# A change to a kernel

A Trainium2 kernel in raw Bass. Each change is traced through the code before it is run; then its result is given, and at the end why.

## The inputs

From the reference program:

~~~python
kernel_name = 'mk_adj_preln_d2_adj_512_3db684'
~~~

The reference program's inputs, by name, type and shape:

~~~text
x: float32 [4096, 512]
adj: float32 [4096, 4096]
L0_gnn_W: float32 [8, 512, 64]
L0_gnn_a_origin: float32 [8, 64]
L0_gnn_a_dst: float32 [8, 64]
L1_gnn_Wks: float32 [8, 512, 64]
L1_gnn_Wqs: float32 [8, 512, 64]
L1_gnn_Wvs: float32 [8, 512, 64]
L1_gnn_Wo: float32 [8, 64, 512]
~~~

## The kernel

This version passes the check below. Parts that the changes do not touch are left out, as marked.

~~~python
import concourse.bass as bass
from concourse import mybir
from contextlib import ExitStack
F32 = mybir.dt.float32
BF16 = mybir.dt.bfloat16
FP16 = mybir.dt.float16
FP8 = mybir.dt.float8e4
U8 = mybir.dt.uint8
U16 = mybir.dt.uint16
ALU = mybir.AluOpType
ACT = mybir.ActivationFunctionType
AX = mybir.AxisListType
RMAX = bass.bass_isa.ReduceOp.max
P = 128
N = 4096
D = 512
H = 8
HD = D // H
NT = N // P
FC = D // P
PAIRS = H // 2
BLK = 512
NB = N // BLK
TB = BLK // P
CH = 4
KC = NT // CH
CW = N // CH
# ... lines 28 to 44 left out
KB = 1024
def graph_layers(nc, x, adj, w0, a_dst, wk, wq, wv, wo, out):
    ctx = ExitStack()
    with ctx:
        def sb(name, shape, dt):
            return ctx.enter_context(nc.sbuf_tensor(name, shape, dt))
        def sem(name):
            return ctx.enter_context(nc.semaphore(name))
        adjt_dram = nc.dram_tensor("adjt_dram", [NT, P, N], U8, kind="Internal").ap()
        x1_dram = nc.dram_tensor("x1_dram", [N, D], F32, kind="Internal").ap()
        w_dram = nc.dram_tensor("w_dram", [4, P, 2 * FC * D], FP16, kind="Internal").ap()
        q_dram = nc.dram_tensor("q_dram", [NB, PAIRS, P, 2 * BLK], FP16, kind="Internal").ap()
        nodes = sb("nodes", [P, NT, D], F32)
        wide = sb("wide", [P, 96 * KB // 4], F32)
        work = sb("work", [P, 45568 // 4], F32)
        def part(region, at, nbytes, dt):
            return region[:, at // 4:(at + nbytes) // 4].bitcast(dt)
        hta = part(wide, 0, 4 * KB, F32).rearrange("p (b c n) -> p b c n", b=2, c=FC)
        ha = part(wide, 4 * KB, 8 * KB, F32).rearrange("p (b n) -> p b n", b=TB)
        w0_sb = part(wide, 12 * KB, 8 * KB, F32).rearrange("p (c n) -> p c n", c=FC)
        adst = part(wide, 20 * KB, 2 * KB, F32)
        prod = part(wide, 22 * KB, 4 * KB, F32).rearrange("p (b n) -> p b n", b=2)
        wf = part(wide, 28 * KB, 32 * KB, F32).rearrange("p (m n) -> p m n", m=4)
        wsplit = part(wide, 60 * KB, 32 * KB, FP16).rearrange("p (m s n) -> p m s n", m=4, s=2)
        emx = part(wide, 0, 96 * KB, BF16).rearrange("p (t s n) -> p t s n", t=NT, s=3)
        emx_pair = part(wide, 0, 96 * KB, FP16).rearrange("p (t s n) -> p t s n", t=NT, s=3)
        tall = part(work, 38 * KB, KB, F32).rearrange("p (t h) -> p t h", t=NT)
        expt = part(work, 39 * KB, KB, F32).rearrange("p (t h) -> p t h", t=NT)
        esplit = part(work, 40 * KB, 3 * KB // 2, BF16).rearrange("p (t s h) -> p t s h", t=NT, s=3)
        esplit_pair = part(work, 40 * KB, 3 * KB // 2, FP16).rearrange("p (t s h) -> p t s h", t=NT, s=3)
        erest = part(work, 42 * KB, KB, F32).rearrange("p (t h) -> p t h", t=NT)
        adjf = part(work, 0, 16 * KB, F32).rearrange("p (c n) -> p c n", c=CH)
        edges = part(work, 16 * KB, 4 * KB, BF16).rearrange("p (b n) -> p b n", b=2)
        packed = part(work, 20 * KB, 4 * KB, U16).rearrange("p (s n) -> p s n", s=HALVES)
        turned = part(work, 24 * KB, 12 * KB, U16).rearrange("p (b g n) -> p b g n", b=AB, g=NT // 2)
        turned_bytes = part(work, 24 * KB, 12 * KB, U8).rearrange("p (b n) -> p b n", b=AB)
        adjt_bytes = part(work, 24 * KB, 12 * KB, U8).rearrange("p (b g n w) -> p b g n w", b=AB, g=NT // 2, w=2)
        adjt = part(work, 24 * KB, 12 * KB, FP8).rearrange("p (b g n w) -> p b g n w", b=AB, g=NT // 2, w=2)
        xt = part(work, 36 * KB, 4 * KB, F32).rearrange("p (b n) -> p b n", b=2)
        att0 = part(work, 42 * KB, 2 * KB, F32)
        halves = part(work, 0, 8 * KB, FP16).rearrange("p (j s n) -> p j s n", j=TB, s=2)
        wq_sb = part(work, 24 * KB, 8 * KB, FP16).rearrange("p (s c n) -> p s c n", s=2, c=FC)
        wk_sb = part(work, 8 * KB, 8 * KB, FP16).rearrange("p (s c n) -> p s c n", s=2, c=FC)
        wv_sb = part(work, 16 * KB, 8 * KB, FP16).rearrange("p (s c n) -> p s c n", s=2, c=FC)
        wo_sb = part(work, 24 * KB, 8 * KB, FP16).rearrange("p (s c n) -> p s c n", s=2, c=FC)
# ... lines 90 to 95 stand in the diff
        mask_all = part(wide, 64 * KB, 16 * KB, U8).rearrange("p (t k n) -> p t k n", t=TB, k=NT)
        mask = part(wide, 64 * KB, 16 * KB, U8).rearrange("p (t g n w) -> p t g n w", t=TB, g=NT // 2, w=2)
        qs = [part(wide, at * KB, 2 * KB, FP16).rearrange("p (s n) -> p s n", s=2) for at in (92, 94, 80, 82)]
        own_prob = [part(wide, at * KB, 4 * KB, F32).rearrange("p (h n) -> p h n", h=2) for at in (84, 88)]
        last_values = part(wide, 84 * KB, 2 * KB, F32)
        xo_last = part(wide, 88 * KB, 4 * KB, F32).rearrange("p (b n) -> p b n", b=2)
        prob = part(work, 0, PB * 4 * KB, F32).rearrange("p (b h n) -> p b h n", b=PB, h=2)
        mask_float = part(wide, 64 * KB, 16 * KB, FP8).rearrange("p (t g n w) -> p t g n w", t=TB, g=NT // 2, w=2)
        pool_sum = part(work, 16 * KB, 4 * KB, F32).rearrange("p (h n) -> p h n", h=2)
        own_sum = part(work, 20 * KB, 4 * KB, F32).rearrange("p (h n) -> p h n", h=2)
        xo = part(work, 40 * KB, 4 * KB, F32).rearrange("p (b n) -> p b n", b=2)
        ot = part(work, 32 * KB, 8 * KB, F32).rearrange("p (r n) -> p r n", r=PAIRS)
        ot_pair = part(work, 32 * KB, 8 * KB, FP16).rearrange("p (r s n) -> p r s n", r=PAIRS, s=2)
        identf = sb("identf", [P, P], F32)
        identb = sb("identb", [P, P], BF16)
        headones = sb("headones", [P, P], BF16)
        onesf = sb("onesf", [P, P], F32)
        loops = sb("loops", [P, P], U8)
        blocker = part(work, 44 * KB, 256, BF16)
        vscale = part(work, 44 * KB + 256, 128, F32)
        stats = sb("stats", [P, TB, 6], F32)
        mv = sb("mv", [P, NT, 2], F32)
        mv1 = sb("mv1", [P, 2, 2], F32)
        mva = sb("mva", [P, TB, 2], F32)
        std = sb("std", [P, NT], F32)
        rstd = sb("rstd", [P, NT], F32)
# ... lines 122 to 132 left out
        nm2_two, nm2_max = ext[0:2, 0:2], ext[0:2, 2:3]
        nm2, nm2_all = small[:, 40:42], small[:, 42:44]
        s_prod, s_root, alpha, neg_shift = (small[:, k:k + 1] for k in (44, 45, 46, 47))
        bank = [ctx.enter_context(nc.psum_tensor(f"bank{i}", [P, BLK], F32)) for i in range(6, 8)]
        score = [ctx.enter_context(nc.psum_tensor(f"score{i}", [P, 2, BLK], F32)) for i in range(SB)]
        bank = [sc[:, e, :] for sc in score for e in range(2)] + [b[:, :] for b in bank]
# ... lines 139 to 155 left out
        adj_in = [sem(f"adj_in{c}") for c in range(CH)]
        c_cast, c_pack, c_first, c_mm, c_acc = (sem(n) for n in ("c_cast", "c_pack", "c_first", "c_mm", "c_acc"))
        turned_in = [[sem(f"turned_in{b}_{s}") for s in range(HALVES)] for b in range(AB)]
        blocker_ready, flipped, own_exp = sem("blocker_ready"), sem("flipped"), sem("own_exp")
# ... lines 160 to 164 left out
        wq_in, wk_in, wv_in, wo_in = (sem(n) for n in ("wq_in", "wk_in", "wv_in", "wo_in"))
# ... lines 166 to 168 left out
        d_h, d_h_hi, d_h_lo, d_v, d_vout = (sem(n) for n in ("d_h", "d_h_hi", "d_h_lo", "d_v", "d_vout"))
        ht_in = [sem(f"ht_in{u}") for u in range(2)]
        d_qk, d_hi, d_lo, d_sq, d_nrm, d_nmax = (sem(n) for n in ("d_qk", "d_hi", "d_lo", "d_sq", "d_nrm", "d_nmax"))
        q_out = [sem(f"q_out{r}") for r in range(PAIRS)]
        d_nm2_turned, d_nm2_max, d_nm2_sent = (sem(n) for n in ("d_nm2_turned", "d_nm2_max", "d_nm2_sent"))
        pool_back = sem("pool_back")
        exp_there = sem("exp_there")
        d_nm2, d_nm2_all, d_sprod, d_root, d_shift = (sem(n) for n in ("d_nm2", "d_nm2_all", "d_sprod", "d_root", "d_shift"))
        q_in = [sem(f"q_in{r}") for r in range(PAIRS)]
        mask_in = [sem(f"mask_in{c}") for c in range(CH)]
        s_ready, s_exp, p_masked, pv_done, den_done = (sem(n) for n in ("s_ready", "s_exp", "p_masked", "pv_done", "den_done"))
# ... lines 180 to 187 left out
        PRODUCTS = [(a, b, c) for c in range(FC) for a, b in ((0, 0), (0, 1), (1, 0))]
# ... lines 189 to 201 left out
        after = {20: 0, 22: 1, 26: 2, 28: 3}
# ... lines 203 to 209 left out
        assert all(at % TOGETHER == 1 for at, (kind, k) in enumerate(ring) if kind == "scores" and k % NT in OWN)
        def projected(g, idx, s):
            if idx < PAIRS:
                return keys[:, s, idx, bass.ds(g * BLK, BLK)]
            return qst[:, idx - PAIRS, s, :]
# ... lines 215 to 218 left out
        PACK_AT = {(NB - 4 + i // 3, 1 + i % 3): i for i in range(3 * CH - 1)}
        TURN_AT = {(NB - 3, 0): (0, 0), (NB - 3, 3): (0, 1), (NB - 2, 2): (1, 0), (NB - 1, 0): (1, 1), (NB - 1, 3): (2, 0)}
        def settled(engine):
            engine.sem_inc(waits_passed, 1)
        block = ctx.enter_context(nc.Block())
        @block.sync
        def _(sp):
            for r in range(PAIRS):
                sp.sem_inc(q_out[r], 16)
            for g in range(NB):
                sp.dma_start(nodes[:, g * TB:(g + 1) * TB, :].rearrange("p (a b) d -> p a b d", b=2),
                             x[g * BLK:(g + 1) * BLK, :].rearrange("(a p b) d -> p a b d", p=P, b=2)).then_inc(x_in[min(g, 2 * AHEAD)], 16)
                if g == 0:
                    for c in range(FC):
# ... lines 233 to 235 left out
            for m, w in enumerate((wq, wk, wv, wo)):
                for c in range(FC):
# ... lines 238 to 242 left out
            def load_adj(n, c):
                sp.wait_ge(c_cast, CH * n + c + 1)
# ... lines 245 to 255 left out
            def store_x1(t):
                sp.wait_ge(c_x1, 2 + t + 1)
                sp.dma_start(x1_dram[t * P:(t + 1) * P, :], nodes[:, t, :]).then_inc(x1_out if t < EARLY else x1_last_out, 16)
            for c in range(CH):
                load_adj(0, c)
            def store_split(m):
                sp.wait_ge(w_lo, m + 1)
                sp.dma_start(w_dram[m, :, :], wsplit[:, m, :, :].rearrange("p s n -> p (s n)")).then_inc(w_out, 16)
            store_split(0)
            store_split(1)
            for c in range(CH):
                load_adj(1, c)
            store_split(2)
            store_split(3)
            for n in range(2, AB + 1):
                for c in range(CH):
                    load_adj(n, c)
            load_x(0)
            load_x(1)
            def load_split(dst, m, s):
                sp.dma_start(dst.rearrange("p s c n -> p (s c n)"), w_dram[m, :, :]).then_inc(s, 16)
            def load_projections():
                sp.wait_ge(w_out, 16 * 4)
                sp.wait_ge(c_cast, CH + CH * NT)
                load_split(wk_sb, 1, wk_in)
                for b in range(AB):
                    for h in range(HALVES):
                        sp.wait_ge(turned_in[b][h], 16 * ((NT - 1 - b) // AB + 1))
                load_split(wv_sb, 2, wv_in)
# ... lines 285 to 291 stand in the diff
                    load_projections()
                store_adjt(t)
                if t + AB + 1 < NT:
                    for c in range(CH):
                        load_adj(t + AB + 1, c)
                if t == NT - 1:
                    sp.wait_ge(c_early, 1)
                    turn_rows(0)
                store_x1(t)
                if t + 2 < NT:
                    load_x(t + 2)
            sp.wait_ge(c_mm, 2 + NT)
            for b in range(AB):
                sp.wait_ge(adjt_out[b], 16 * ((NT - 1 - b) // AB + 1))
            load_split(wq_sb, 0, wq_in)
            def store_q(g, r):
                sp.wait_ge(d_lo, 2 + g * 8 + PAIRS + r + 1)
                settled(sp)
                sp.dma_start(q_dram[bass.ds(g, 1), r, :, :].rearrange("o p n -> (o p) n"),
                             qst[:, r, :, :].rearrange("p s n -> p (s n)")).then_inc(q_out[r], 16)
            def load_q(qb, r):
                sp.wait_ge(s_ready, STEPS * qb + NT * (r + 1))
                settled(sp)
                sp.dma_start(qs[r].rearrange("p s n -> p (s n)"),
                             q_dram[bass.ds(qb, 1), r, :, :].rearrange("o p n -> (o p) n")).then_inc(q_in[r], 16)
            def load_mask(qb, c):
                sp.wait_ge(p_masked, STEPS * qb + STEPS - NT + KC * (c + 1))
                settled(sp)
                sp.dma_start(mask_all[:, :, c * KC:(c + 1) * KC, :].rearrange("p t k n -> p t (k n)"),
                             adjt_dram[bass.ds(qb * TB, TB), :, c * CW:(c + 1) * CW].rearrange("t p n -> p t n")
                             ).then_inc(mask_in[c], 16)
            for g in range(NB - 1):
                if g:
                    sp.wait_ge(d_qk, 2 + 8 * g)
                turn_rows(g + 1)
                for r in range(PAIRS):
                    store_q(g, r)
# ... lines 329 to 338 stand in the diff
            load_q(0, 2)
            load_q(0, 3)
            sp.wait_ge(d_qk, 2 + 8 * NB)
            load_split(wo_sb, 3, wo_in)
            def load_block(qb):
                load_q(qb, 0)
                load_q(qb, 1)
                load_q(qb, 2)
                for c in range(CH - 1):
                    load_mask(qb, c)
                load_q(qb, 3)
                load_mask(qb, CH - 1)
            def load_x1(qb, r):
                sp.wait_ge(out_stored[r % 2], 16 * (2 * qb + r // 2 + 1))
                settled(sp)
                sp.dma_start(xo[:, r % 2, :], x1_dram[bass.ds(qb * BLK + r * P, P), :]).then_inc(xo_in[r % 2], 16)
            def store_out(qb, r):
                sp.wait_ge(out_ready, TB * qb + r + 1)
                settled(sp)
                sp.dma_start(out_rows[bass.ds(qb * (TB // 2) + r // 2, 1), r % 2, :, :].rearrange("o p d -> (o p) d"), xo[:, r % 2, :]).then_inc(out_stored[r % 2], 16)
            def finish_block(qb):
                load_x1(qb, 0)
                load_x1(qb, 1)
                store_out(qb, 0)
                load_x1(qb, 2)
# ... lines 364 to 386 left out
        def _(pool):
            nc.gpsimd.memset(identf[:, :], 0.0).then_inc(zeroed, 1)
            nc.gpsimd.memset(identb[:, :], 0.0).then_inc(zeroed, 1)
            nc.gpsimd.memset(onesf[:, :], 1.0).then_inc(consts_ready, 1)
            nc.gpsimd.memset(eps_c, EPS).then_inc(consts_ready, 1)
            nc.gpsimd.memset(esplit[:, :, 2, :], 0.0).then_inc(e_zero, 1)
            nc.gpsimd.memset(vscale[:, :], 1.0).then_inc(zeroed, 1)
            pool.wait_ge(zeroed, 3)
            for kt in OWN:
                nc.gpsimd.memset(vscale[:, kt:kt + 1], float(EDGE_BYTE)).then_inc(consts_ready, 1)
            for m in (identf, identb):
# ... lines 398 to 407 left out
            def low_rows(g):
                for j in range(TB):
# ... lines 410 to 412 left out
                    settled(pool)
                    nc.gpsimd.tensor_tensor(halves[:, j, 1, :], hd[:, j % 2, :], halves[:, j, 0, :], ALU.subtract).then_inc(d_h_lo, 1)
            def squares(g):
                for idx in range(8):
                    pool.wait_ge(d_hi, g * 8 + idx + 1)
                    pool.wait_ge(d_nrm, g * 8 + idx + 1)
                    high = projected(g, idx, 0)
                    nc.gpsimd.tensor_tensor(sq[:, idx % 2, :], high, high, ALU.mult).then_inc(d_sq, 1)
# ... lines 421 to 428 left out
            for qb in range(NB):
                for r in range(PAIRS):
                    pair = PAIRS * qb + r
                    for n in range(1, len(SHARED)):
                        k = r * NT + SHARED[n]
                        pool.wait_ge(p_masked, STEPS * (qb + 1) + k + 1)
                        if n == 1:
                            pool.wait_ge(sums_joined, pair + 1)
                            nc.gpsimd.tensor_tensor(pool_sum, prob[:, (shared_place(k) - 1) % PB, :, :],
                                                    prob[:, shared_place(k) % PB, :, :], ALU.add).then_inc(pool_added, 1)
                        else:
                            pool.wait_ge(pool_added, POOL_ADDS * (pair + 1) + n - 1)
                            nc.gpsimd.tensor_tensor(pool_sum, pool_sum, prob[:, shared_place(k) % PB, :, :], ALU.add).then_inc(pool_added, 1)
        @block.scalar
        def _(act):
            act.wait_ge(consts_ready, CONSTS)
            act.sem_inc(a_mx, 2)
            def std_a(g):
                act.wait_ge(aggr_done, TB * (g + 1))
                settled(act)
                nc.scalar.activation(std[:, bass.ds(g * TB, TB)], mv[:, bass.ds(g * TB, TB), 1], ACT.Sqrt, bias=eps_c).then_inc(std_done, 1)
            def norm_a(g, j):
# ... lines 451 to 454 left out
                nc.scalar.activation(ha[:, j, :], nodes[:, bass.ds(t, 1), :].rearrange("p o d -> p (o d)"), ACT.Relu,
                                     bias=nmr[:, bass.ds(t, 1)], scale=rstd[:, bass.ds(t, 1)]).then_inc(a_h, 1)
            def block_a(g, more_stats, more, weights=(), at=None):
                if more_stats:
                    std_a(g + AHEAD)
                for j in range(TB):
# ... lines 461 to 463 left out
                    if weights:
                        m = weights[j // 2]
                        if j % 2 == 0:
                            act.wait_ge(w_scale, 1)
                            nc.scalar.activation(wf[:, m, :], wf[:, m, :], ACT.Copy, scale=wscale[:, m:m + 1]).then_inc(w_scaled, 1)
# ... lines 469 to 472 left out
                    settled(act)
                    nc.scalar.copy(nodes[:, bass.ds(t, 1), :].rearrange("p o d -> p (o d)"), bank[2 + j % 2]).then_inc(a_mx, 1)
                    if (at, j) in TURN_AT:
                        turn(*TURN_AT[at, j])
            def turn(n, h):
                b = n % AB
                act.wait_ge(c_pack, CH * n + CH // HALVES * (h + 1))
# ... lines 480 to 501 left out
            with act.If(is_wide > 0):
                nc.scalar.activation(esplit[:, :, 0, :], expt, ACT.Copy, scale=E_TOP).then_inc(e_hi, 1)
                act.wait_ge(e_rest, 1)
                nc.scalar.copy(esplit[:, :, 1, :], erest).then_inc(e_mid, 1)
                for g in range(len(GROUPS) + 1):
                    if g < len(GROUPS):
                        a, b = GROUPS[g]
                        act.wait_ge(b_val, g + 1)
                        nc.scalar.copy(emx[:, a:b, 0, :], nodes[:, a:b, :]).then_inc(b_hi, 1)
                    if g == 1:
                        turn(2, 1)
                    if g >= 1:
                        a, b = GROUPS[g - 1]
                        act.wait_ge(b_rest, g)
                        nc.scalar.copy(emx[:, a:b, 1, :], nodes[:, a:b, :]).then_inc(b_mid, 1)
            with act.Else():
                nc.scalar.activation(esplit_pair[:, :, 0, :], expt, ACT.Copy, scale=E_TOP).then_inc(e_hi, 1)
                for g, (a, b) in enumerate(GROUPS):
                    act.wait_ge(b_val, g + 1)
                    nc.scalar.copy(emx_pair[:, a:b, 0, :], nodes[:, a:b, :]).then_inc(b_hi, 1)
                    if g == 1:
                        turn(2, 1)
            for n in range(AB, NT):
                for h in range(HALVES):
                    turn(n, h)
            act.wait_ge(c_mv, EARLY)
            nc.scalar.activation(std[:, 0:EARLY], mv[:, 0:EARLY, 1], ACT.Sqrt, bias=eps_c).then_inc(std_done, 1)
            act.sem_inc(d_vout, 2)
            def norm_tile(t, j):
                row = nodes[:, bass.ds(t, 1), :].rearrange("p o d -> p (o d)")
                nc.scalar.activation(halves[:, j, 0, :], row, ACT.Relu, bias=nmr[:, bass.ds(t, 1)], scale=rstd[:, bass.ds(t, 1)]).then_inc(d_h_hi, 1)
                act.wait_ge(d_h_lo, t + 1)
                settled(act)
                nc.scalar.activation(hd[:, j % 2, :], row, ACT.Relu, bias=nmr[:, bass.ds(t, 1)], scale=rstd[:, bass.ds(t, 1)]).then_inc(d_h, 1)
            act.wait_ge(nmr_done, NB + 1)
            act.wait_ge(c_cast, CH + CH * NT)
            act.wait_ge(c_mm, 2 + NT - 2)
            act.wait_ge(adjt_out[AB - 1], 16 * (NT // AB))
            for j in range(TB):
                norm_tile(j, j)
            act.wait_ge(c_mv, NT)
# ... lines 543 to 557 stand in the diff
                        act.wait_ge(q_out[idx - PAIRS], 16 * (g + 1))
                        act.wait_ge(d_sq, g * 8 + idx - 3)
# ... lines 560 to 571 stand in the diff
                if r == 0 and not first:
                    act.wait_ge(wo_done, TB * qb)
                act.wait_ge(pv_done, PB + STEPS * qb + (r + 1) * NT)
                nc.scalar.copy(ot[:, r, :], bank[6]).then_inc(o_copied, 1)
            def attention_high(qb, r):
                act.wait_ge(divided, PAIRS * qb + r + 1)
                nc.scalar.copy(ot_pair[:, r, 0, :], bank[7]).then_inc(ot_high, 1)
            def flip(qb, kt):
                act.wait_ge(mask_in[kt // KC], 16 * (qb + 1))
                nc.scalar.activation(mask[:, :, kt // 2, :, kt % 2], mask[:, :, kt // 2, :, kt % 2], ACT.Copy, bias=float(EDGE_BYTE), scale=-1.0).then_inc(flipped, 1)
            def exps(qb, first):
                for at, (kind, k) in enumerate(ring):
                    if kind == "output":
                        continue
                    if k + LEAD in OWN:
                        flip(qb, k + LEAD)
                    act.wait_ge(s_ready, STEPS * (qb + 1) + k + 1)
                    sc = score[at % SB][:, :, :]
                    if k % NT in OWN:
                        place = own_place(k)
                        used = own_tile(place - OB)
                        if place >= OB or not first:
                            act.wait_ge(pv_done, PB + STEPS * qb + used + 1)
                        nc.scalar.activation(own_prob[place % OB], sc, ACT.Exp, bias=neg_shift, scale=alpha).then_inc(own_exp, 1)
                    nc.scalar.activation(sc, sc, ACT.Exp, bias=neg_shift, scale=alpha).then_inc(s_exp, 1)
                    if k % NT == 1 and k > NT:
# ... lines 598 to 608 left out
            nc.scalar.copy(last_values, bank[6]).then_inc(o_copied, 1)
# ... lines 610 to 614 left out
        def _(dve):
# ... lines 616 to 619 left out
            dve.sem_inc(c_cast, CH)
            dve.sem_inc(c_acc, 2)
            dve.sem_inc(c_x1, 2)
            def stats_a(g):
                for j in range(TB):
                    t = g * TB + j
                    nc.vector.bn_stats(stats[:, j, :], nodes[:, bass.ds(t, 1), :].rearrange("p o d -> p (o d)")).then_inc(stats_done, 1)
                for j in range(TB):
                    t = g * TB + j
                    dve.wait_ge(stats_done, t + 1)
                    settled(dve)
                    nc.vector.bn_aggr(mva[:, j, :], stats[:, j, :]).then_inc(mva_done, 1)
                dve.wait_ge(mva_done, TB * (g + 1))
                nc.vector.tensor_copy(mv[:, bass.ds(g * TB, TB), :], mva[:, :, :]).then_inc(aggr_done, TB)
            def factors_a(g):
                cols = bass.ds(g * TB, TB)
                dve.wait_ge(std_done, g + 1)
                settled(dve)
                nc.vector.reciprocal(rstd[:, cols], std[:, cols]).then_inc(rstd_done, 1)
                dve.wait_ge(rstd_done, g + 1)
                settled(dve)
                nc.vector.scalar_tensor_tensor(out=nmr[:, cols], in0=mv[:, cols, 0], scalar=-1.0, in1=rstd[:, cols],
                                               op0=ALU.mult, op1=ALU.mult).then_inc(nmr_done, 1)
            def copy_ha(t, j):
                dve.wait_ge(a_tr, TB + t + 1)
                dve.wait_ge(a_mm, t + 1)
                nc.vector.tensor_copy(hta[:, j % 2, :, :], bank[j % 2].rearrange("p (c n) -> p c n", c=FC)).then_inc(a_ht, 1)
            def logits_a(t, j):
                dve.wait_ge(a_mx, 2 + t + 1)
                nc.vector.tensor_tensor(prod[:, j % 2, :], nodes[:, bass.ds(t, 1), :].rearrange("p o d -> p (o d)"),
                                        adst, ALU.mult).then_inc(a_prod, 1)
                nc.vector.tensor_reduce(mabs[:, bass.ds(t, 1)], nodes[:, bass.ds(t, 1), :].rearrange("p o d -> p (o d)"),
                                        AX.X, ALU.max, apply_absolute_value=True).then_inc(a_mabs, 1)
                dve.wait_ge(a_prod, t + 1)
                nc.vector.tensor_reduce(tall[:, bass.ds(t, 1), :].rearrange("p o h -> p (o h)"),
                                        prod[:, j % 2, :].rearrange("p (h d) -> p h d", h=H), AX.X, ALU.add).then_inc(a_t, 1)
            def block_a(g, more_stats, more, weights=(), at=None):
                if more_stats:
                    stats_a(g + AHEAD)
                for j in range(TB):
# ... lines 660 to 669 left out
                    if (at, j) in PACK_AT:
                        i = PACK_AT[at, j]
                        edges_of(i // CH, i % CH)
                        if i:
                            pack((i - 1) // CH, (i - 1) % CH)
            def edges_of(n, c):
                dve.wait_ge(adj_in[c], 16 * (n + 1))
                if CH * n + c >= 2:
                    dve.wait_ge(c_pack, CH * n + c - 1)
                nc.vector.tensor_scalar(edges[:, c % 2, :], adjf[:, c, :], 0.0, float(EDGE_BYTE), ALU.is_gt, ALU.mult).then_inc(c_cast, 1)
            def pack(n, c):
                h, at = c // (CH // HALVES), c % (CH // HALVES)
                if n and at == 0:
                    dve.wait_ge(turned_in[(n - 1) % AB][h], 16 * ((n - 1) // AB + 1))
                dve.wait_ge(c_cast, CH + CH * n + c + 1)
# ... lines 685 to 687 left out
            def pack_tile(n):
                for c in range(CH):
# ... lines 690 to 692 left out
                pack(n, CH - 1)
# ... lines 694 to 705 left out
            dve.wait_ge(w_in, 16 * 4 * FC)
# ... lines 707 to 730 left out
            edges_of(2, CH - 1)
# ... lines 732 to 745 left out
            def weigh(g):
                a, b = GROUPS[g]
                v = nodes[:, a:b, :].rearrange("p t (h d) -> p (t h) d", h=H)
                e = expt[:, a:b, :].rearrange("p t (h o) -> p (t h) o", o=1).broadcast_to([P, (b - a) * H, HD])
                nc.vector.scalar_tensor_tensor(out=v, in0=v, scalar=mx_scale, in1=e, op0=ALU.mult, op1=ALU.mult).then_inc(b_val, 1)
            def rest(g, high, out, done):
                a, b = GROUPS[g]
                nc.vector.tensor_tensor(out[:, a:b, :], nodes[:, a:b, :], high[:, a:b, 0, :], ALU.subtract).then_inc(done, 1)
# ... lines 754 to 757 left out
            with dve.If(is_wide > 0):
                pack(2, CH - 2)
                pack(2, CH - 1)
# ... lines 761 to 764 left out
                for g in range(len(GROUPS) + 1):
# ... lines 766 to 769 left out
                    if g < len(GROUPS):
                        weigh(g)
                        dve.wait_ge(b_hi, g + 1)
                        rest(g, emx, nodes, b_rest)
                    if g >= 1:
                        a, b = GROUPS[g - 1]
                        dve.wait_ge(b_mid, g)
                        nc.vector.tensor_tensor(emx[:, a:b, 2, :], nodes[:, a:b, :], emx[:, a:b, 1, :], ALU.subtract).then_inc(b_low, 1)
            with dve.Else():
# ... lines 779 to 783 left out
                pack(2, CH - 2)
                pack(2, CH - 1)
# ... lines 786 to 792 left out
            nc.vector.tensor_scalar(loops[:, :], identf[:, :], float(EDGE_BYTE), None, ALU.mult).then_inc(loops_ready, 1)
# ... lines 794 to 798 left out
            def finish_tile(t):
                u = t % 2
                dve.wait_ge(c_mm, 2 + t + 1)
                nc.vector.tensor_reduce(den8, bank[AB + t % AB][:, 0:3 * H].rearrange("p (s h) -> p h s", s=3), AX.X, ALU.add).then_inc(c_den, 1)
# ... lines 803 to 807 left out
                nc.vector.tensor_tensor(att0.rearrange("p (h d) -> p h d", h=H), bank[t % AB].rearrange("p (h d) -> p h d", h=H),
# ... lines 809 to 812 left out
                row = nodes[:, t, :]
# ... lines 814 to 820 left out
            dve.sem_inc(d_lo, 2)
# ... lines 822 to 836 left out
            def norms(g, idx):
                kind = 1 if idx < PAIRS else 0
                dve.wait_ge(d_nrm, 2 + g * 8 + idx + 1)
                nc.vector.tensor_reduce(norm_max[:, bass.ds(g * 8 + kind * PAIRS + idx % PAIRS, 1)],
                                        bank[6 + idx % 2], AX.X, ALU.max).then_inc(d_nmax, 1)
            with dve.Fori(0, NB) as g:
                for idx in range(8):
                    dve.wait_ge(d_hi, g * 8 + idx + 1)
                    settled(dve)
                    nc.vector.tensor_tensor(projected(g, idx, 1), bank[4 + idx % 2], projected(g, idx, 0), ALU.subtract).then_inc(d_lo, 1)
                    if idx >= 2:
                        norms(g, idx - 2)
# ... lines 849 to 851 left out
            for kind in range(2):
                nc.vector.tensor_reduce(nm2[:, kind:kind + 1],
                                        norm_max.rearrange("p (g k r) -> p k g r", g=NB, k=2)[:, kind, :, :],
                                        AX.XY, ALU.max).then_inc(d_nm2, 1)
            nc.vector.scalar_tensor_tensor(out=alpha, in0=wmax_all[:, 0:1], scalar=1.0 / (HD ** 0.5 * W_TOP * W_TOP),
                                           in1=wmax_all[:, 1:2], op0=ALU.mult, op1=ALU.mult).then_inc(d_alpha, 1)
            dve.wait_ge(d_nm2_turned, 1)
            nc.vector.tensor_reduce(nm2_max, bank[7][0:2, 0:P], AX.X, ALU.max).then_inc(d_nm2_max, 1)
            dve.wait_ge(d_nm2_max, 1)
            nc.vector.tensor_scalar(nm2_two, identf[0:2, 0:2], nm2_max, None, ALU.mult).then_inc(d_nm2_max, 1)
            dve.wait_ge(d_nm2_sent, 1)
            nc.vector.tensor_copy(nm2_all, bank[7][:, P:P + 2]).then_inc(d_nm2_all, 1)
# ... lines 864 to 872 left out
            def add_own(qb, k, sc):
                pair = PAIRS * qb + k // NT
                if k % NT == OWN[0]:
                    dve.wait_ge(den_done, pair + 1)
# ... lines 877 to 885 left out
            def invert(qb, r, j):
                if j == 0:
                    dve.wait_ge(den_done, 1 + PAIRS * qb + r + 1)
                part_of = bank[7][:, j * P:(j + 1) * P]
                nc.vector.reciprocal(part_of, part_of).then_inc(rden_done, 1)
            def divide(qb, r):
                dve.wait_ge(rden_done, TB * (PAIRS * qb + r + 1))
                dve.wait_ge(o_copied, 1 + PAIRS * qb + r + 1)
                nc.vector.tensor_tensor(bank[7], ot[:, r, :], bank[7], ALU.mult).then_inc(divided, 1)
            def attention_low(qb, r):
                dve.wait_ge(ot_high, PAIRS * qb + r + 1)
                nc.vector.tensor_tensor(ot_pair[:, r, 1, :], bank[7], ot_pair[:, r, 0, :], ALU.subtract).then_inc(ot_done, 1)
            def add_x1(qb, r, src):
                dve.wait_ge(wo_done, TB * qb + r + 1)
                dve.wait_ge(xo_in[r % 2], 16 * (2 * qb + r // 2 + 1))
                nc.vector.scalar_tensor_tensor(out=xo[:, r % 2, :], in0=src, scalar=out_over, in1=xo[:, r % 2, :],
                                               op0=ALU.mult, op1=ALU.add).then_inc(out_ready, 1)
            def masks(qb, first):
                for at, (kind, k) in enumerate(ring):
# ... lines 905 to 936 left out
            def divide_last(j):
# ... lines 938 to 940 left out
                nc.vector.tensor_tensor(last_values[:, cols], last_values[:, cols], bank[7][:, cols], ALU.mult).then_inc(last_divided, 1)
# ... lines 942 to 946 left out
            def add_x1_last(r):
# ... lines 948 to 952 left out
                rows = xo[:, r, :] if r < 2 else xo_last[:, r - 2, :]
                nc.vector.scalar_tensor_tensor(out=rows, in0=score[r // 2][:, r % 2, :], scalar=out_over, in1=rows,
# ... lines 955 to 965 left out
        def _(pe):
# ... lines 967 to 970 left out
            pe.sem_inc(d_v, 2)
            pe.sem_inc(d_qk, 2)
            pe.sem_inc(d_nrm, 2)
            pe.sem_inc(s_ready, STEPS)
            def transpose_a(t, j):
                pe.wait_ge(a_h, t + 1)
                pe.wait_ge(a_ht, t + 1)
                for c in range(FC):
                    last = nc.tensor.transpose(bank[j % 2][:, c * P:(c + 1) * P], ha[:, j % TB, c * P:(c + 1) * P], identf[:, :])
                last.then_inc(a_tr, 1)
            def block_a(g, more):
                for j in range(TB):
# ... lines 983 to 987 left out
                    for c in range(FC):
                        last = nc.tensor.matmul(bank[2 + j % 2], hta[:, j % 2, c, :], w0_sb[:, c, :], start=c == 0, stop=c == FC - 1)
                    last.then_inc(a_mm, 1)
            transpose_a(0, 0)
            transpose_a(1, 1)
            pe.wait_ge(w0_in, 16 * FC)
# ... lines 994 to 996 left out
            def gather(t, k, first, last_k, emx_parts, e_parts, parts):
                u = t % AB
                w = adjt[:, u, k // 2, :, k % 2]
                for s in range(parts):
                    nc.tensor.matmul(bank[u], w, emx_parts[:, k, s, :], start=first and s == 0, stop=last_k and s == parts - 1)
                return nc.tensor.matmul(bank[AB + u][:, 0:3 * H], w, e_parts[:, k, :, :].rearrange("p s h -> p (s h)"),
# ... lines 1003 to 1005 left out
            def attend_three(*how):
# ... lines 1007 to 1010 left out
                for g, (a, b) in enumerate(GROUPS + [(NT, NT)]):
                    if g < len(GROUPS):
                        pe.wait_ge(b_low, g + 1)
                    for t in range(AB):
# ... lines 1015 to 1019 left out
                        for k in keys_now:
                            if k % (NT // HALVES) == 0:
                                turned_there(t, k // (NT // HALVES))
                            last = gather(t, k, k == 0, k == NT - 1, *how)
                            if k == t // 2 * 2 + 1:
                                last.then_inc(c_first, 1)
                            if k == NT - 1:
                                last.then_inc(c_mm, 1)
            UNDER = range(64 // 3, 72 // 3)
            def attend(t, *how):
                pe.wait_ge(c_acc, 2 + t - AB + 1)
                for h in range(HALVES):
                    turned_there(t, h)
                a = t // 2
                order = [2 * a, 2 * a + 1] + [k for k in range(NT) if k // 2 != a]
                if t == NT - 1:
                    order = order[:2] + list(UNDER) + [k for k in order[2:] if k not in UNDER]
                for n, k in enumerate(order):
                    last = gather(t, k, n == 0, n == NT - 1, *how)
                    if n == 1:
                        last.then_inc(c_first, 1)
                    if t == NT - 1 and n == 1 + len(UNDER):
                        last.then_inc(c_early, 1)
                last.then_inc(c_mm, 1)
            def attend_all(*how):
                attend_three(*how)
                for t in range(AB, NT):
                    attend(t, *how)
            pe.wait_ge(b_flag, 1)
            is_wide = pe.value_load(wide_range[0:1, 0:1], min_val=0, max_val=1)
            with pe.If(is_wide > 0):
                attend_all(emx, esplit, 3)
            with pe.Else():
                attend_all(emx_pair, esplit_pair, 2)
            def norm(g, idx):
# ... lines 1055 to 1102 stand in the diff
                r, kt = k // NT, k % NT
                if kt == 0:
                    pe.wait_ge(q_in[r], 16 * (qb + 1))
                for n, (ks, s) in enumerate(((0, 0), (0, 1), (1, 0))):
                    for e in range(2):
                        rows = slice(e * HD, (e + 1) * HD)
                        last = nc.tensor.matmul(score[buf][:, e, :], keys[rows, ks, r, kt * P:(kt + 1) * P],
                                                qs[r][rows, s, :], start=n == 0, stop=n == 2 and kt not in OWN)
                if kt not in OWN:
                    last.then_inc(s_ready, 1)
            def block_out(qb, k, buf):
                r, kt = k // NT, k % NT
                if r == 0:
                    pe.wait_ge(flipped, len(OWN) * qb + OWN.index(kt) + 1)
                    settled(pe)
                for e in range(2):
                    for f in range(2):
                        cols = slice(f * HD, (f + 1) * HD)
                        last = nc.tensor.matmul(score[buf][cols, e, :], blocker[:, cols], mask_float[:, :, kt // 2, :, kt % 2], start=False, stop=True)
                last.then_inc(s_ready, 1)
            def output(qb, r, buf):
                pe.wait_ge(ot_done, 1 + PAIRS * (qb + 1))
                for n, (os, ws, c) in enumerate(PRODUCTS):
                    last = nc.tensor.matmul(score[buf][:, 0, :], ot_pair[:, c, os, r * P:(r + 1) * P], wo_sb[:, ws, c, :],
                                            start=n == 0, stop=n == len(PRODUCTS) - 1)
                last.then_inc(wo_done, 1)
            def values(qb, k):
# ... lines 1130 to 1139 left out
                for e in range(2):
                    last = nc.tensor.matmul(bank[6][e * HD:(e + 1) * HD, :],
                                            nodes[:, kt, (2 * r + e) * HD:(2 * r + e + 1) * HD],
                                            p[:, e, :], start=kt == 0, stop=kt == NT - 1)
                last.then_inc(pv_done, 1)
            def denominators(qb, r):
                pe.wait_ge(ot_done, PAIRS * qb + r + 1)
                pe.wait_ge(sums_joined, 1 + PAIRS * qb + r + 1)
                for e in range(2):
                    last = nc.tensor.matmul(bank[7][e * HD:(e + 1) * HD, :], onesf[:, 0:HD], own_sum[:, e, :], start=True, stop=True)
                last.then_inc(den_done, 1)
            def slot_free(qb, first, at):
                before, k = ring[at - SB]
                if before == "scores":
                    if at >= SB or not first:
                        pe.wait_ge(p_masked, STEPS * (qb + 1 if at >= SB else qb) + k + 1)
                elif not first:
                    pe.wait_ge(out_ready, TB * (qb - 1) + k + 1)
            def place(qb, first, at):
                kind, k = ring[at]
                if kind == "scores":
                    scores(qb, k, at % SB)
                elif not first:
                    output(qb - 1, k, at % SB)
            def gather(qb, first, at):
                kind, k = ring[at]
                if kind != "scores" or at < 0 and first:
                    return
                of = qb if at >= 0 else qb - 1
                values(of, k)
                if k % NT == SUM_UP and k > NT:
# ... lines 1171 to 1188 stand in the diff
                        gather(qb, first, a)
            attention(0, True)
            pe.wait_ge(wo_in, 16)
            for qb in range(1, NB):
                attention(qb, False)
            for at in range(-TOGETHER, 0):
                values(NB - 1, ring[at][1])
            def output_last(r, pairs):
                products = [p for p in PRODUCTS if p[2] in pairs]
                for n, (os, ws, c) in enumerate(products):
                    last = nc.tensor.matmul(score[r // 2][:, r % 2, :], ot_pair[:, c, os, r * P:(r + 1) * P], wo_sb[:, ws, c, :],
                                            start=n == 0 and c == 0, stop=n == len(products) - 1 and c == PAIRS - 1)
                return last
            def denominators_last(sums, first):
                for e in range(2):
                    last = nc.tensor.matmul(bank[7][e * HD:(e + 1) * HD, :], onesf[:, 0:HD], sums[:, e, :], start=first, stop=not first)
                return last
            pe.wait_ge(p_masked, STEPS * (NB + 1))
            pe.wait_ge(out_ready, TB * (NB - 1))
            pe.wait_ge(ot_done, PAIRS * NB)
            output_last(0, range(PAIRS - 1))
            denominators_last(own_sum, True)
            output_last(1, range(PAIRS - 1))
            pe.wait_ge(pool_added, POOL_ADDS * (PAIRS * NB + 1))
            denominators_last(pool_sum, False).then_inc(den_done, 1)
            output_last(2, range(PAIRS - 1))
# ... lines 1215 to 1235 left out
~~~

## The check

Each version is built for the chip and then run in the instruction-level simulator with its race detector on. The run must end, and the outputs must be finite and agree with the reference within bounds. A version can fail by a data race, a semaphore race, a deadlock, NaN or inf, wrong values, a read of memory that it has not written, or a refusal by the build. The simulator fills memory that was never written with NaN and refuses most reads of bytes that still belong to an earlier tile.

## Change 1, to the kernel above

~~~diff
--- before.py
+++ after.py
@@ -90,6 +90,9 @@
         hd = part(work, 32 * KB, 4 * KB, F32).rearrange("p (b n) -> p b n", b=2)
         keys = part(wide, 0, 64 * KB, FP16).rearrange("p (s r n) -> p s r n", s=2, r=PAIRS)
         htd = part(wide, 64 * KB, 16 * KB, FP16).rearrange("p (b s c n) -> p b s c n", b=2, s=2, c=FC)
+        htd_last = part(work, 36 * KB, 8 * KB, FP16).rearrange("p (s c n) -> p s c n", s=2, c=FC)
+        rows_turned = [htd_last if g == NB - 1 else htd[:, g % 2, :, :, :] for g in range(NB)]
+        LAST_BANKS = (2, 3, 4, 5)
         qst = part(wide, 80 * KB, 8 * KB, FP16).rearrange("p (r s n) -> p r s n", r=PAIRS, s=2)
         sq = part(wide, 88 * KB, 2 * KB, BF16).rearrange("p (b n) -> p b n", b=2)
         norm_max = part(wide, 90 * KB, 4 * NB * 8, F32)
@@ -285,7 +288,7 @@
             def turn_rows(g):
                 for j in range(TB):
                     sp.wait_ge(d_h_lo, 2 + g * TB + j + 1)
-                    sp.dma_start(htd[:, g % 2, :, :, j * P:(j + 1) * P].rearrange("p s c n -> p (s c) n"),
+                    sp.dma_start(rows_turned[g][:, :, :, j * P:(j + 1) * P].rearrange("p s c n -> p (s c) n"),
                                  halves[:, j, :, :].rearrange("p s n -> p (s n)"), transpose=True).then_inc(ht_in[g % 2], 16)
             for t in range(NT):
                 if t == NT - 2:
@@ -329,10 +332,11 @@
             for r in range(2):
                 sp.wait_ge(q_out[r], 16 * 2)
                 load_q(0, r)
+            sp.wait_ge(d_qk, 2 + 8 * (NB - 1))
+            for c in range(CH):
+                load_mask(0, c)
             for r in range(PAIRS):
                 store_q(NB - 1, r)
-            for c in range(CH):
-                load_mask(0, c)
             sp.wait_ge(d_sq, 4 + 8 * NB)
             for r in range(PAIRS):
                 sp.wait_ge(q_out[r], 16 * (NB + 1))
@@ -543,15 +547,12 @@
             nc.scalar.activation(std[:, EARLY:NT], mv[:, EARLY:NT, 1], ACT.Sqrt, bias=eps_c).then_inc(std_done, 1)
             act.wait_ge(x1_out, 16 * EARLY)
             act.wait_ge(nmr_done, NB + 2)
-            def project(g, last):
-                for j in range(TB):
-                    t = g * TB + j
-                    act.wait_ge(d_v, 2 + t + 1)
-                    settled(act)
-                    nc.scalar.activation(nodes[:, bass.ds(t, 1), :].rearrange("p o d -> p (o d)"), bank[2 + j % 2], ACT.Copy,
-                                         scale=vscale[:, bass.ds(t, 1)]).then_inc(d_vout, 1)
-                    if not last:
-                        norm_tile(t + TB, j)
+            def values_out(t, src):
+                act.wait_ge(d_v, 2 + t + 1)
+                settled(act)
+                nc.scalar.activation(nodes[:, bass.ds(t, 1), :].rearrange("p o d -> p (o d)"), src, ACT.Copy,
+                                     scale=vscale[:, bass.ds(t, 1)]).then_inc(d_vout, 1)
+            def keys_and_queries(g):
                 for idx in range(8):
                     act.wait_ge(d_qk, 2 + g * 8 + idx + 1)
                     if idx >= PAIRS:
@@ -560,12 +561,18 @@
                     settled(act)
                     nc.scalar.copy(projected(g, idx, 0), bank[4 + idx % 2]).then_inc(d_hi, 1)
             with act.Fori(0, NB - 1) as g:
-                project(g, False)
+                for j in range(TB):
+                    values_out(g * TB + j, bank[2 + j % 2])
+                    norm_tile((g + 1) * TB + j, j)
+                keys_and_queries(g)
+            keys_and_queries(NB - 1)
             act.wait_ge(x1_last_out, 16 * TB)
-            project(NB - 1, True)
+            for j in range(TB - 1):
+                values_out((NB - 1) * TB + j, bank[LAST_BANKS[j]])
             act.wait_ge(d_sprod, 1)
             nc.scalar.activation(s_root, s_prod, ACT.Sqrt).then_inc(d_root, 1)
             nc.scalar.activation(small[:, 57:58], eps_c, ACT.Exp).then_inc(exp_there, 1)
+            values_out(NT - 1, bank[LAST_BANKS[TB - 1]])
             act.wait_ge(d_shift, 1)
             act.sem_inc(o_copied, 1)
             def copy_attention(qb, r, first=False):
@@ -1055,48 +1062,71 @@
                 pe.wait_ge(d_sq, 4 + g * 8 + idx + 1)
                 pe.wait_ge(d_nmax, g * 8 + idx + 1)
                 nc.tensor.matmul(bank[6 + idx % 2], headones[:, :], sq[:, idx % 2, :], start=True, stop=True).then_inc(d_nrm, 1)
-            def project(g, u, i, first_block, last_block):
+            def largest_norms_turned():
+                pe.wait_ge(d_nm2, 2)
+                nc.tensor.transpose(bank[7][0:2, 0:P], nm2, identf[:, :]).then_inc(d_nm2_turned, 1)
+            def largest_norms_sent():
+                pe.wait_ge(d_nm2_max, 2)
+                nc.tensor.matmul(bank[7][:, P:P + 2], onesf[0:2, :], nm2_two, start=True, stop=True).then_inc(d_nm2_sent, 1)
+            def values_of(g, j, rows, to):
+                pe.wait_ge(d_vout, g * TB + j + 1)
+                for n, (hs, ws, c) in enumerate(PRODUCTS):
+                    last = nc.tensor.matmul(to, rows[:, hs, c, j * P:(j + 1) * P], wv_sb[:, ws, c, :],
+                                            start=n == 0, stop=n == len(PRODUCTS) - 1)
+                last.then_inc(d_v, 1)
+            def keys_or_queries_of(g, idx, rows, first_block):
+                w = wk_sb if idx < PAIRS else wq_sb
+                pair = idx % PAIRS
+                pe.wait_ge(d_lo, g * 8 + idx + 1)
+                if first_block and idx == PAIRS:
+                    pe.wait_ge(wq_in, 16)
+                for n, (ws, hs, c) in enumerate(PRODUCTS):
+                    last = nc.tensor.matmul(bank[4 + idx % 2], w[:, ws, c, pair * P:(pair + 1) * P], rows[:, hs, c, :],
+                                            start=n == 0, stop=n == len(PRODUCTS) - 1)
+                last.then_inc(d_qk, 1)
+            def project(g, u, i, first_block):
+                rows = htd[:, u, :, :, :]
                 pe.wait_ge(ht_in[u], 16 * TB * (i + 1))
                 if first_block:
                     pe.wait_ge(c_acc, 2 + NT - 1)
                 for j in range(TB):
-                    t = g * TB + j
-                    pe.wait_ge(d_vout, t + 1)
-                    for n, (hs, ws, c) in enumerate(PRODUCTS):
-                        last = nc.tensor.matmul(bank[2 + j % 2], htd[:, u, hs, c, j * P:(j + 1) * P], wv_sb[:, ws, c, :],
-                                                start=n == 0, stop=n == len(PRODUCTS) - 1)
-                    last.then_inc(d_v, 1)
+                    values_of(g, j, rows, bank[2 + j % 2])
                     if first_block and j == 0:
                         pe.wait_ge(c_acc, 2 + NT)
                     if not first_block and j < 2:
                         norm(g - 1, 6 + j)
                 for idx in range(8):
-                    w = wk_sb if idx < PAIRS else wq_sb
-                    pair = idx % PAIRS
-                    pe.wait_ge(d_lo, g * 8 + idx + 1)
-                    if first_block and idx == PAIRS:
-                        pe.wait_ge(wq_in, 16)
-                    for n, (ws, hs, c) in enumerate(PRODUCTS):
-                        last = nc.tensor.matmul(bank[4 + idx % 2], w[:, ws, c, pair * P:(pair + 1) * P], htd[:, u, hs, c, :],
-                                                start=n == 0, stop=n == len(PRODUCTS) - 1)
-                    last.then_inc(d_qk, 1)
+                    keys_or_queries_of(g, idx, rows, first_block)
                     if idx >= 2:
                         norm(g, idx - 2)
-                if last_block:
-                    norm(g, 6)
-                    norm(g, 7)
+            def project_last(g):
+                pe.wait_ge(ht_in[g % 2], 16 * TB * (g // 2 + 1))
+                for idx in range(8):
+                    keys_or_queries_of(g, idx, htd_last, False)
+                    norm(g - 1 if idx < 2 else g, (idx - 2) % 8)
+                for j in range(TB):
+                    if j >= 2:
+                        pe.wait_ge(d_lo, 2 + 8 * g + 6 + j - 1)
+                    values_of(g, j, htd_last, bank[LAST_BANKS[j]])
+                    if j == 0:
+                        norm(g, 6)
+                        norm(g, 7)
+                    if j == 1:
+                        largest_norms_turned()
+                    if j == 2:
+                        largest_norms_sent()
             for s in (wv_in, wk_in):
                 pe.wait_ge(s, 16)
-            project(0, 0, 0, True, False)
-            project(1, 1, 0, False, False)
+            project(0, 0, 0, True)
+            project(1, 1, 0, False)
             with pe.Fori(1, NB // 2 - 1) as i:
-                project(2 * i, 0, i, False, False)
-                project(2 * i + 1, 1, i, False, False)
-            project(NB - 2, 0, NB // 2 - 1, False, False)
-            project(NB - 1, 1, NB // 2 - 1, False, True)
+                project(2 * i, 0, i, False)
+                project(2 * i + 1, 1, i, False)
+            project(NB - 2, 0, NB // 2 - 1, False)
+            project_last(NB - 1)
             pe.sem_inc(pv_done, PB)
             pe.sem_inc(den_done, 1)
-            pe.wait_ge(d_vout, 2 + NT)
+            pe.wait_ge(d_vout, 2 + NT - 2)
             pe.wait_ge(d_lo, 2 + 8 * NB)
             pe.wait_ge(blocker_ready, 1)
             def scores(qb, k, buf):
@@ -1171,18 +1201,13 @@
                     denominators(of, k // NT - 1)
                 elif k == SUM_UP and not first:
                     denominators(of - 1, PAIRS - 1)
-            def largest_norms():
-                pe.wait_ge(d_nm2, 2)
-                nc.tensor.transpose(bank[7][0:2, 0:P], nm2, identf[:, :]).then_inc(d_nm2_turned, 1)
-                pe.wait_ge(d_nm2_max, 2)
-                nc.tensor.matmul(bank[7][:, P:P + 2], onesf[0:2, :], nm2_two, start=True, stop=True).then_inc(d_nm2_sent, 1)
             def attention(qb, first):
                 for at in range(0, len(ring), TOGETHER):
                     for a in range(at, at + TOGETHER):
                         slot_free(qb, first, a)
                         place(qb, first, a)
                     if first and at == 0:
-                        largest_norms()
+                        pe.wait_ge(d_vout, 2 + NT)
                     if ring[at + 1][0] == "scores" and ring[at + 1][1] % NT in OWN:
                         block_out(qb, ring[at + 1][1], (at + 1) % SB)
                     for a in range(at - TOGETHER, at):
~~~

### Trace

1. Hunks in order.
- Buffers: `htd_last` is `work` bytes 36–44 KB. `rows_turned` selects it for g=7, and `LAST_BANKS` is 2,3,4,5.
- SP `turn_rows`: the transposing DMA's destination comes from `rows_turned[g]`, with semaphore `ht_in[g % 2]`.
- SP: the four `load_mask(0, c)` into `wide` 64–80 KB move before `store_q(7, r)`, behind a new wait `d_qk` ≥ 58.
- ACT: `project` splits into `values_out` and `keys_and_queries`. Block 7 does keys and queries first, then three values, the root and Exp, then value tile 31.
- PE: `project_last` does keys/queries, values, norms and the two largest-norm steps. The wait before attention falls from `d_vout` 34 to 32.
- PE attention: `largest_norms()` becomes a wait for `d_vout` ≥ 34.

2. Geometry. NT=32, NB=8, TB=4, FC=4, PAIRS=4. `turned` holds 12 KB in AB buffers of (NT/2)·128·2 = 4 KB, so AB=3. `bank` must reach index 7 as 2·SB+2 entries, so SB=3: score buffers are banks 0–1, 2–3 and 4–5. `htd_last` needs 2·4·512·2 = 8192 bytes, ending at 45056 of 45568. `blocker` starts exactly there, `hd` ends at 36 KB, and wq/wo end at 32 KB. The allocation does not grow.

3. Who else uses 36–44 KB? Before: `xt`, `tall`, `expt`, `esplit` (and its view `esplit_pair`), `erest`, `att0`. SP has passed `store_x1(t)` for every t, with `c_x1` ≥ 2+t+1, when the final rows exist. It also waits on `d_h_lo`, which depends on factors from those rows. The g=7 transposes are issued after both, so the old contents are finished.

After: `ot` covers 32–40 KB. Its first write waits `pv_done` for 32 value products, issued on PE after `project_last`. The Trainium skill's tensor engine page states that matmuls start and end in program order, so all `htd_last` reads are done. `xo` covers 40–44 KB, overlapping the s=1 half. `load_x1(0, 0)` waits `out_stored`, whose initial value and calling loop are left out. If it stands behind `load_block(1)`, then `s_ready` ≥ STEPS+32 covers it. This point cannot be fully closed from print.

4. Is the DMA destination shaped legally? `rows_turned[7][:, :, :, j*P:(j+1)*P]` is p,s,c,n, as the sliced `htd[:, g % 2, :, :, :]` is, and both rearrange to p,(s c),n. Elements are 2 bytes and the offset 36 KB is a multiple of 32. `ht_in[1]` gets 64 from each of blocks 1,3,5,7 = 256. PE waits 16·4·(7//2+1) = 256. Block 5 had been consumed before block 7 is issued, because SP waited `d_qk` ≥ 50, so no increments mix.

5. Early mask loads. They overwrite both halves of `htd`. With 2 initial counts, `d_qk` = 58 means query 7 of block 6 is complete. Block 6's values and all earlier blocks precede it on PE, and block 7 reads only `htd_last`. No reader remains. The area 64–80 KB does not reach `qst` at 80 KB. `load_mask` also waits on `p_masked`; for qb=0 its largest target is 128−32+32 = STEPS, and its seed is in left-out lines, unchanged. Does the wait hold back something block 6 needs? `store_q(6, r)` is issued before it, and ACT's block 6 needs `q_out` ≥ 112, given by stores through block 5. No cycle.

6. PE block 7, first trips. idx 0 waits `d_lo` ≥ 57, which is block 6 idx 6, the last user of bank 4. Then `norm(6, 6)` follows, since (0−2)%8=6. idx 1 waits 58, then `norm(6, 7)`. idx 2 waits 59 = block 7 idx 0. DVE can reach that because both block 6 norms are already issued, even if its left-out loop tail waits for them. ACT reaches `keys_and_queries(7)` after its block 6 loop trip. It needs `q_out` ≥ 128, and the seed 16 plus seven stores gives 128. Middle, idx 5: `norm(7, 3)`. Last, idx 7: `d_lo` ≥ 64, then `norm(7, 5)`. The PE norm sequence 6,7,0..5 then 6,7 preserves the numbering of `d_nrm`.

7. Values of block 7, by hand.
- j=0: `d_vout` ≥ 29 means tile 26 is copied, the last reader of bank 2.
- j=1: ≥ 30 means tile 27, bank 3.
- j=2: `d_vout` ≥ 31 and `d_lo` ≥ 2+56+6+1 = 65, block 7 idx 6, so bank 4 is free. DVE's read follows ACT's through `d_hi`.
- j=3: `d_lo` ≥ 66 frees bank 5, and `d_vout` ≥ 32 means tile 29.
Both readers of each bank are ordered before the new write. ACT reads tiles 28,29,30 from 2,3,4 and tile 31 from `LAST_BANKS[3]`=5, which matches PE.

8. Could the node rows be overwritten too soon? Rows 28–31 are read by `norm_tile` on ACT earlier and stored to `x1_dram`; `act.wait_ge(x1_last_out, 16 * TB)` stands before the first new write. That wait moved behind keys only. `wv_sb` at 16–24 KB is read later now: `wo_sb` goes to 24–32 KB after `d_qk` ≥ 66, when wq is no longer read, and `own_sum`/`pool_sum` are written after exponentials, hence after PE scores.

9. Largest norms: deadlock or bank 7 clash? After value 0 come `norm(7, 6)` and `norm(7, 7)`. Their squares need `d_nrm` 63 and 64, given with seed 2 by norms (7,4) and (7,5). DVE then reduces and gives `d_nm2` = 2, after which the transpose writes bank 7. `d_nm2_max` ≥ 2 follows DVE's read of it. PE then sends, after value 2. ACT at that time needs only `d_v` ≥ 33 for tile 30, already issued, then `d_sprod`. PE's value 3 needs tile 29, not ACT's root. ACT's tile 31 needs `d_v` ≥ 34 and no attention. The chain ends. DVE lines 864–872 are left out but hold no changed producer.

10. Attention start with `d_vout` ≥ 32. The groups place `at` to `at+TOGETHER-1`. Value tiles 30 and 31 may still be read in banks 4 and 5, which are score buffer 2. Does the first group touch it? TOGETHER is not printed. The assertion `at % TOGETHER == 1` with block-out only at `ring[at + 1]` fits 2, giving buffers 0 and 1, banks 0–3. Banks 2 and 3 were read by tiles 28 and 29, finished at 32. The wait for 34 precedes group at=2, which is the first to use banks 4–5, and also precedes every `values` read of `nodes`. With TOGETHER=3 it would race, but nothing printed points to that.

11. Does the wait for 34 before `block_out` cycle? ACT's tile 31 comes before `d_shift` and flips, so PE does not hold it. `keys` are complete by `d_lo` ≥ 66. `largest_norms` has no remaining caller shown. `project` has no stale five-argument call left.

12. Weighing. Every printed count, bank and byte range closes. The riskiest new access is the value product into banks 4 and 5, closed by `pe.wait_ge(d_lo, 2 + 8 * g + 6 + j - 1)` and, for scores, by `pe.wait_ge(d_vout, 2 + NT)`. The remaining doubt is the unseen TOGETHER and the first `xo` load. The forecast is a pass.

Verdict before the run: it passes the check (chance of passing: 84 in 100).

### Result

The version failed with a data race.

~~~text
RaceCondition: Single-core race (core 0)
WRITE(wide) without proper synchronization with prior op READ(wide) that updates q_out2 to 144, but this WRITE only waited on q_out2 >= 128. The prior op is SDMA packets on HWDGE queue of SP (qSPDynamicHW) engines 0,1,2,3,4,5,6,7,8,9,10,11,12,13,14,15 (#328 on engine 0).
Prior Instruction I-743 :  SP DMACopy out=[dt.float16@q_dram_set+3932160:[[1024, 128], [1, 1024]]] in=[dt.float16@wide_set+43008:[[49152, 128], [1, 1024]]] queue=qSPDynamicHW mode=Copy oob_is_err=True cce_op=AluOpType.bypass single_packet=False ant_dge_precooked=True  update:S[q_out2]+=16
Current Instruction I-4157 : ACT Activation wait:S[s_ready]>=134 out=[dt.float32@wide_set+21504:[[24576, 128], [1, 1024]]] in=[dt.float32@score2_set:[[1024, 128], [1, 1024]], dt.float32@small_set+47:[[60, 128], [1, 1]], dt.float32@small_set+46:[[60, 128], [1, 1]], 0] func=ActivationFunctionType.Exp  update:S[own_exp]++1
~~~

## Trying a fix

The message sets the SP store of `qst[:, 2]` (`wide` from byte 86016, which is 84 KB) against ACT's first `own_prob[0]` write, 84 to 88 KB. `s_ready` 134 is STEPS plus k=5 plus 1. The eighth store brings `q_out2` to 144, seed 16 included, but ACT has waited only for 128, in block 7. Before the change, `store_q(7, r)` preceded the mask loads on one queue. A later packet's write follows an earlier packet's read in each ring, so `mask_in`, awaited by `flip`, also covered the stores. Moving `load_mask(0, c)` ahead removed that cover. `own_prob[0]` spans `qst` rows 2 and 3, so ACT's write must be ordered after both stores. Rows 0 and 1 are overwritten only by SP's `load_q(0, 2)` and `load_q(0, 3)`, behind `q_out` waits. Waiting on ACT keeps the early mask loads.

~~~diff
--- before.py
+++ after.py
@@ -575,4 +575,6 @@
             values_out(NT - 1, bank[LAST_BANKS[TB - 1]])
             act.wait_ge(d_shift, 1)
+            for r in range(2, PAIRS):
+                act.wait_ge(q_out[r], 16 * (NB + 1))
             act.sem_inc(o_copied, 1)
             def copy_attention(qb, r, first=False):
~~~

Both stores that read 84 to 88 KB are complete at 144, and ACT now waits for that before any attention exponential. No later store raises these counts. The stores need `d_lo` up to 66, which does not depend on attention, so no cycle appears. The remaining risk is a second fault hidden by the first: the unseen TOGETHER and the first `xo` load over `htd_last`. Both are likely ordered, so a pass is favoured. Chance of passing: 86 in 100.

The patched version passed the check.

The pass confirms that waiting on ACT for the block 7 stores of rows 2 and 3 closes the reported race, with the early mask loads kept; the patched version was not run on a chip. The patch cures the fault. The wait need not stand on ACT itself: one on PE before the block-out product that gives `s_ready` 134 would order the write too. Its place is also earlier than the reported write requires: ACT holds everything after `d_shift` for both stores, although the reported write goes to `own_prob[0]`, and `own_prob[1]` starts at 88 KB, past `qst`.

## Why change 1 failed

The deciding rule, from the message and the order within one ring: a write over a DMA's source must be ordered after that DMA's read. A wait on a later DMA can supply this when both use the same rings, as the stores and mask loads did before the change. The DMA page of the Trainium skill likewise has each engine's semaphore increment land only after every earlier write from that engine. Once the masks go first, the order has to come from the store's own full count or from that of a DMA issued behind the store in the same rings, waited for by ACT or by something that ACT waits for. On a chip nothing orders the pair either, so a late store could send probabilities as queries; not run.

The trace in hindsight. Step 5 stopped short. Besides the waits and cycles of the moved loads, it checked only their destination: "No reader remains. The area 64–80 KB does not reach `qst` at 80 KB." It never asked what the old order, stores and then masks, had guaranteed to waiters on `mask_in`. No step compared `qst` (80–88 KB) with `own_prob` at 84 and 88 KB, although both lines are printed. Asking who overwrites the source of each `store_q(NB - 1, r)` would have led from SP, which waits for the stores, to ACT, which did not.

Step 12 closed the count of risks too early, and its sentence "Every printed count, bank and byte range closes" is false: bytes 84 to 88 KB do not close, since ACT's last printed wait on `q_out[2]` is for 128 and the last store brings it to 144. It ranked banks 4 and 5 as the riskiest access, and the message does not concern them. Its two remaining doubts, TOGETHER and the first `xo` load, did not show as faults when the patched version ran.

To carry over. When a DMA is moved ahead of others on one queue, list every engine that waits on its semaphore and ask whether that wait also covered the transfers once issued before it. Then find who overwrites those transfers' sources, and which wait orders that write after the transfers' reads.
